# A change to a kernel

A Trainium2 kernel in raw Bass. Each change is traced through the code before it is run; then its result is given, and at the end why.

## The inputs

The reference program's inputs, by name, type and shape:

~~~text
dense_ctx: float32 [1024, 16]
ids: int32 [1024, 39]
tbl_0: float32 [125000, 16]
tbl_1: float32 [1000, 16]
tbl_2: float32 [1250, 16]
tbl_3: float32 [1000, 16]
tbl_4: float32 [1000, 16]
tbl_5: float32 [1000, 16]
tbl_6: float32 [125000, 16]
tbl_7: float32 [1000, 16]
tbl_8: float32 [125000, 16]
tbl_9: float32 [1250, 16]
tbl_10: float32 [12500, 16]
tbl_11: float32 [1000, 16]
tbl_12: float32 [12500, 16]
tbl_13: float32 [125000, 16]
tbl_14: float32 [125000, 16]
tbl_15: float32 [1250, 16]
tbl_16: float32 [1000, 16]
tbl_17: float32 [12500, 16]
tbl_18: float32 [1250, 16]
tbl_19: float32 [12500, 16]
tbl_20: float32 [12500, 16]
tbl_21: float32 [1000, 16]
tbl_22: float32 [1000, 16]
tbl_23: float32 [1250, 16]
tbl_24: float32 [1000, 16]
tbl_25: float32 [1000, 16]
tbl_26: float32 [1000, 16]
tbl_27: float32 [1000, 16]
tbl_28: float32 [1000, 16]
tbl_29: float32 [12500, 16]
tbl_30: float32 [125000, 16]
tbl_31: float32 [1000, 16]
tbl_32: float32 [125000, 16]
tbl_33: float32 [125000, 16]
tbl_34: float32 [1000, 16]
tbl_35: float32 [12500, 16]
tbl_36: float32 [1250, 16]
tbl_37: float32 [125000, 16]
tbl_38: float32 [125000, 16]
W_top1: float32 [272, 512]
b_top1: float32 [512]
W_top2: float32 [512, 256]
b_top2: float32 [256]
W_top3: float32 [256, 1]
L0_rec_w0: float32 [39, 39, 128]
L0_rec_w1: float32 [39, 64, 128]
L0_rec_w2: float32 [39, 64, 128]
L0_rec_b0: float32 [128]
L0_rec_b1: float32 [128]
L0_rec_b2: float32 [128]
~~~

## The kernel

This version passes the check below.

~~~python
from contextlib import ExitStack
import concourse.bass as bass
from concourse import mybir
P = 128
F32 = mybir.dt.float32
I32 = mybir.dt.int32
ALU = mybir.AluOpType
ACT = mybir.ActivationFunctionType
AX = mybir.AxisListType
BATCH, FIELDS, DIM = 1024, 39, 16
SIZE = 128
HALF = SIZE // 2
DENSE, TOP1, TOP2 = 16, 512, 256
BT = P
NBT = BATCH // BT
DT = 4
COLS = DT * BT
TPB = DIM // DT
TILES = NBT * TPB
DELTAS = FIELDS // 2 + 1
REP0 = 3
ROWS0 = REP0 * FIELDS
CH0 = -(-DELTAS // REP0)
LAST0 = (DELTAS - REP0 * (CH0 - 1)) * FIELDS
R, C = 8, 16
NI = -(-FIELDS // R)
NJ = HALF // C
CHK = NI * NJ
PER_STEP = CH0 + 2 * CHK
RING = 6
T_SLOTS = 4
A_SLOTS = 4
def layers_of(step):
    return [(layer, step - layer) for layer in range(3) if 0 <= step - layer < TILES]
def count_of(layer):
    return CH0 if layer == 0 else CHK
def slot_of(layer, c):
    return (c + (0, CH0, CH0 + CHK)[layer]) % RING
def number_products():
    first, back, last, n = {}, {}, {}, 0
    for step in range(TILES + 2):
        for layer, _ in layers_of(step):
            first[step, layer] = n
            for c in range(count_of(layer)):
                s = slot_of(layer, c)
                back[step, layer, c] = n - last[s] if s in last else None
                last[s] = n
                n += 1
    return first, back
FIRST, BACK = number_products()
def known(i):
    return type(i) is int
def tile_exists(i, j, lag):
    return not known(i) or 0 <= TPB * i + j - lag < TILES
def product_number(i, j, layer, c=0):
    if known(i):
        return FIRST[TPB * i + j, layer] + c
    return (i - 1) * (TPB * PER_STEP) + (FIRST[TPB + j, layer] + c)
def product_back(i, j, layer, c):
    return BACK[(TPB * i + j if known(i) else TPB + j), layer, c]
for _s in range(TPB, TPB * (NBT - 1)):
    for _l in range(3):
        assert FIRST[_s, _l] == FIRST[TPB + _s % TPB, _l] + (_s // TPB - 1) * TPB * PER_STEP
        for _c in range(count_of(_l)):
            assert BACK[_s, _l, _c] == BACK[TPB + _s % TPB, _l, _c]
def turn(i, j, lag, slots):
    return i * (TPB // slots) + (j - lag) // slots
def build(nc, tables, ids, ident, w0a, w0b, w1, w2, biases, dense_t, wt1, wt1d, wt2, wt3, out):
    ctx = ExitStack()
    with ctx:
        def sb(name, shape, dt=F32):
            return ctx.enter_context(nc.sbuf_tensor(name, shape, dt))
        def pb(name, shape):
            return ctx.enter_context(nc.psum_tensor(name, shape, F32))
        def sem(name):
            return ctx.enter_context(nc.semaphore(name))
        id_sb = sb("id_sb", [P, P])
        w0_sb = sb("w0_sb", [ROWS0, CH0, SIZE])
        w0b_sb = sb("w0b_sb", [ROWS0, CH0, SIZE])
        w1_sb = sb("w1_sb", [P, CHK, SIZE])
        w2_sb = sb("w2_sb", [P, CHK, SIZE])
        bias_sb = sb("bias_sb", [P, 9])
        dense_sb = sb("dense_sb", [DENSE, BATCH])
        wt1_sb = sb("wt1_sb", [P, 2, TOP1])
        wt1d_sb = sb("wt1d_sb", [DENSE, TOP1])
        wt2_sb = sb("wt2_sb", [P, TOP1 // P, TOP2])
        wt3_sb = sb("wt3_sb", [P, TOP2 // P])
        idx = sb("idx", [P, FIELDS], I32)
        gathered = sb("gathered", [P, FIELDS, DIM])
        emb = sb("emb", [P, DIM, ROWS0])
        x0 = sb("x0", [ROWS0, T_SLOTS, COLS])
        x0_rot = sb("x0_rot", [ROWS0, 2, CH0, COLS])
        x0_spread = sb("x0_spread", [P, A_SLOTS, NI, COLS])
        x1 = sb("x1", [HALF, 2, COLS])
        x2 = sb("x2", [P, 2, COLS])
        x1_spread = sb("x1_spread", [P, 2, NJ, COLS])
        x2_spread = sb("x2_spread", [P, 2, NJ, COLS])
        prod = sb("prod", [P, RING, COLS])
        direct = sb("direct", [P, 4, COLS])
        direct2 = sb("direct2", [P, 2, COLS])
        part = sb("part", [P, 2, BT, TPB])
        pooled = sb("pooled", [P, 2, BT])
        h1 = sb("h1", [P, TOP1 // P, BT])
        h2 = sb("h2", [P, TOP2 // P, BT])
        y = sb("y", [1, BATCH])
        z = [pb(f"z{layer}", [SIZE, COLS]) for layer in range(3)]
        turned = pb("turned", [P, 2, COLS])
        h1_ps = pb("h1_ps", [P, TOP1 // P, BT])
        h2_ps = pb("h2_ps", [P, TOP2 // P, BT])
        y_ps = pb("y_ps", [1, COLS])
        w0_landed = sem("w0_landed")
        w_landed = sem("w_landed")
        bias_landed = sem("bias_landed")
        id_landed = sem("id_landed")
        top_landed = sem("top_landed")
        w0_summed = sem("w0_summed")
        idx_landed = sem("idx_landed")
        rows_free = sem("rows_free")
        ids_there = sem("ids_there")
        rows_gathered = sem("rows_gathered")
        emb_ready = sem("emb_ready")
        tile_turned = sem("tile_turned")
        x0_ready = sem("x0_ready")
        rot_landed = [sem(f"rot_landed{s}") for s in range(2)]
        spread_landed = [sem(f"spread_landed{s}") for s in range(A_SLOTS)]
        x1_spread_landed = [sem(f"x1_spread_landed{s}") for s in range(2)]
        x2_spread_landed = [sem(f"x2_spread_landed{s}") for s in range(2)]
        x0_saved = sem("x0_saved")
        x1_saved = sem("x1_saved")
        x2_saved = sem("x2_saved")
        product_made = sem("product_made")
        product_used = sem("product_used")
        z_done = [sem(f"z{layer}_done") for layer in range(3)]
        x1_ready = sem("x1_ready")
        x2_ready = sem("x2_ready")
        direct_ready = [sem(f"direct{layer}_ready") for layer in range(3)]
        direct_summed = sem("direct_summed")
        direct2_summed = sem("direct2_summed")
        pooled_ready = sem("pooled_ready")
        h1_done = sem("h1_done")
        h1_ready = sem("h1_ready")
        h2_done = sem("h2_done")
        h2_ready = sem("h2_ready")
        y_done = sem("y_done")
        y_ready = sem("y_ready")
        out_written = sem("out_written")
        x0_dram = nc.dram_tensor("x0_dram", (T_SLOTS, 2 * FIELDS, COLS), F32, kind="Internal")
        x1_dram = nc.dram_tensor("x1_dram", (2, HALF, COLS), F32, kind="Internal")
        x2_dram = nc.dram_tensor("x2_dram", (2, HALF, COLS), F32, kind="Internal")
        block = ctx.enter_context(nc.Block())
        @block.sync
        def _(sp):
            sp.dma_start(id_sb[:], ident).then_inc(id_landed, 16)
            sp.dma_start(bias_sb[:], biases).then_inc(bias_landed, 16)
            sp.dma_start(w0_sb[:], w0a).then_inc(w0_landed, 16)
            sp.dma_start(w0b_sb[:], w0b).then_inc(w0_landed, 16)
            sp.dma_start(w1_sb[:], w1).then_inc(w_landed, 16)
            sp.dma_start(w2_sb[:], w2).then_inc(w_landed, 16)
            for dst, src in ((dense_sb, dense_t), (wt1_sb, wt1), (wt1d_sb, wt1d), (wt2_sb, wt2), (wt3_sb, wt3)):
                sp.dma_start(dst[:], src).then_inc(top_landed, 16)
            def save_x0(i, j, lag):
                slot = (j - lag) % T_SLOTS
                sp.wait_ge(x0_ready, TPB * i + j - lag + 1)
                sp.dma_start(x0_dram[slot], x0[0:2 * FIELDS, slot, :]).then_inc(x0_saved, 16)
            def rotate_x0(i, j, lag):
                slot, r_slot = (j - lag) % T_SLOTS, (j - lag) % 2
                sp.wait_ge(x0_saved, 16 * (TPB * i + j - lag + 1))
                for r in range(REP0):
                    chunks = CH0 if r < LAST0 // FIELDS else CH0 - 1
                    src = bass.AP(x0_dram, (slot * 2 * FIELDS + r) * COLS,
                                  [[COLS, FIELDS], [REP0 * COLS, chunks], [1, COLS]])
                    sp.dma_start(x0_rot[r * FIELDS:(r + 1) * FIELDS, r_slot, 0:chunks, :],
                                 src).then_inc(rot_landed[r_slot], 16)
            def spread_x0(i, j, lag):
                slot = (j - lag) % T_SLOTS
                src = bass.AP(x0_dram, slot * 2 * FIELDS * COLS, [[0, C], [NI * COLS, R], [1, NI * COLS]])
                sp.dma_start(x0_spread[:, slot, :, :].rearrange("p i n -> p (i n)"),
                             src).then_inc(spread_landed[slot], 16)
            def save_half(i, j, lag, x, ready, dram, saved):
                slot = (j - lag) % 2
                sp.wait_ge(ready, TPB * i + j - lag + 1)
                sp.dma_start(dram[slot], x[:, slot, :]).then_inc(saved, 16)
            def spread_half(i, j, lag, dram, saved, spread, landed):
                slot = (j - lag) % 2
                sp.wait_ge(saved, 16 * (TPB * i + j - lag + 1))
                src = bass.AP(dram, slot * HALF * COLS, [[NJ * COLS, C], [0, R], [1, NJ * COLS]])
                sp.dma_start(spread[:, slot, :, :].rearrange("p j n -> p (j n)"),
                             src).then_inc(landed[slot], 16)
            def step(i, j):
                if tile_exists(i, j, -1):
                    save_x0(i, j, -1)
                if tile_exists(i, j, 0):
                    save_half(i, j, 0, x1, x1_ready, x1_dram, x1_saved)
                if tile_exists(i, j, -1):
                    rotate_x0(i, j, -1)
                if tile_exists(i, j, 0):
                    spread_half(i, j, 0, x1_dram, x1_saved, x1_spread, x1_spread_landed)
                if tile_exists(i, j, -1):
                    spread_x0(i, j, -1)
                if tile_exists(i, j, 1):
                    save_half(i, j, 1, x2[HALF:P], x2_ready, x2_dram, x2_saved)
                    spread_half(i, j, 1, x2_dram, x2_saved, x2_spread, x2_spread_landed)
            save_x0(0, 0, 0)
            rotate_x0(0, 0, 0)
            spread_x0(0, 0, 0)
            for j in range(TPB):
                step(0, j)
            with sp.Fori(1, NBT - 1) as i:
                for j in range(TPB):
                    step(i, j)
            for j in range(TPB + 1):
                step(NBT - 1, j)
            sp.wait_ge(y_ready, NBT)
            sp.dma_start(out.rearrange("b o -> o b"), y[:]).then_inc(out_written, 16)
            sp.wait_ge(out_written, 16)
        @block.gpsimd
        def _(pool):
            def gather(b):
                if not known(b) or b > 0:
                    pool.wait_ge(emb_ready, REP0 * b)
                    pool.sem_inc(rows_free, 1)
                pool.dma_start(idx[:], ids[b]).then_inc(idx_landed, 16)
                pool.wait_ge(idx_landed, 16 * (b + 1))
                pool.sem_inc(ids_there, 1)
                for f in range(FIELDS):
                    pool.indirect_dma_start(gathered[:, f, :], None, tables[f],
                                            bass.IndirectOffsetOnAxis(idx[:, f:f + 1], 0)
                                            ).then_inc(rows_gathered, 16)
            gather(0)
            with pool.Fori(1, NBT) as b:
                gather(b)
        @block.tensor
        def _(pe):
            def turn_tile(i, j, lag):
                q, bank = (j - lag) % TPB, (j - lag) % 2
                pe.wait_ge(emb_ready, REP0 * (turn(i, j, lag, TPB) + 1))
                if tile_exists(i, j, lag + 2):
                    pe.wait_ge(x0_ready, TPB * i + j - lag - 1)
                for d in range(DT):
                    mm = nc.tensor.transpose(turned[0:ROWS0, bank, d * BT:(d + 1) * BT],
                                             emb[:, q * DT + d, :], id_sb[:])
                mm.then_inc(tile_turned, 1)
            def interact(i, j, layer):
                t = TPB * i + j - layer
                if tile_exists(i, j, layer + 1):
                    pe.wait_ge(direct_ready[layer], t)
                    if layer < 2:
                        pe.wait_ge((x1_ready, x2_ready)[layer], t)
                for c in range(count_of(layer)):
                    rows, w = P, (w0_sb, w1_sb, w2_sb)[layer]
                    if layer == 0:
                        rows = ROWS0 if c < CH0 - 1 else LAST0
                    pe.wait_ge(product_made, product_number(i, j, layer, c) + 1)
                    mm = nc.tensor.matmul(z[layer][:], w[0:rows, c, :], prod[0:rows, slot_of(layer, c), :],
                                          start=(c == 0), stop=(c == count_of(layer) - 1))
                    mm.then_inc(product_used, 1)
                pe.wait_ge(product_used, product_number(i, j, layer, count_of(layer)))
                pe.sem_inc(z_done[layer], 1)
            def top1(b):
                pe.wait_ge(pooled_ready, 2 * (b + 1))
                if not known(b) or b > 0:
                    pe.wait_ge(h1_ready, 4 * b)
                for m in range(TOP1 // P):
                    for k in range(2):
                        nc.tensor.matmul(h1_ps[:, m, :], wt1_sb[:, k, m * P:(m + 1) * P], pooled[:, k, :],
                                         start=(k == 0), stop=False)
                    mm = nc.tensor.matmul(h1_ps[:, m, :], wt1d_sb[:, m * P:(m + 1) * P],
                                          dense_sb[:, bass.ds(b * BT, BT)], start=False, stop=True)
                mm.then_inc(h1_done, 1)
            def top2(b):
                pe.wait_ge(h1_ready, 4 * (b + 1))
                if not known(b) or b > 0:
                    pe.wait_ge(h2_ready, 2 * b)
                for m in range(TOP2 // P):
                    for k in range(TOP1 // P):
                        mm = nc.tensor.matmul(h2_ps[:, m, :], wt2_sb[:, k, m * P:(m + 1) * P], h1[:, k, :],
                                              start=(k == 0), stop=(k == TOP1 // P - 1))
                mm.then_inc(h2_done, 1)
            def top3(b):
                pe.wait_ge(h2_ready, 2 * (b + 1))
                if not known(b) or b > 0:
                    pe.wait_ge(y_ready, b)
                for k in range(TOP2 // P):
                    mm = nc.tensor.matmul(y_ps[:, 0:BT], wt3_sb[:, k:k + 1], h2[:, k, :],
                                          start=(k == 0), stop=(k == TOP2 // P - 1))
                mm.then_inc(y_done, 1)
            def step(i, j):
                top = (not known(i) or i > 0)
                if tile_exists(i, j, 0):
                    interact(i, j, 0)
                if tile_exists(i, j, -2):
                    turn_tile(i, j, -2)
                if top and j == 3:
                    top3(i - 1)
                if tile_exists(i, j, 1):
                    interact(i, j, 1)
                if top and j == 2:
                    top1(i - 1)
                if tile_exists(i, j, 2):
                    interact(i, j, 2)
                if top and j == 2:
                    top2(i - 1)
            pe.wait_ge(id_landed, 16)
            turn_tile(0, 0, 0)
            turn_tile(0, 1, 0)
            pe.wait_ge(w0_summed, 1)
            pe.wait_ge(w_landed, 32)
            pe.wait_ge(top_landed, 80)
            for j in range(TPB):
                step(0, j)
            with pe.Fori(1, NBT - 1) as i:
                for j in range(TPB):
                    step(i, j)
            for j in range(TPB + 2):
                if j < TPB:
                    step(NBT - 1, j)
                elif j == TPB:
                    interact(NBT - 1, j, 1)
                    interact(NBT - 1, j, 2)
                else:
                    interact(NBT - 1, j, 2)
            top1(NBT - 1)
            top2(NBT - 1)
            top3(NBT - 1)
        @block.vector
        def _(dve):
            def products(i, j, layer):
                lag = layer
                if layer == 0:
                    dve.wait_ge(rot_landed[j % 2], 16 * REP0 * (turn(i, j, 0, 2) + 1))
                else:
                    a = (j - lag) % A_SLOTS
                    dve.wait_ge(spread_landed[a], 16 * (turn(i, j, lag, A_SLOTS) + 1))
                    b = (j - lag) % 2
                    landed = (x1_spread_landed, x2_spread_landed)[layer - 1][b]
                    dve.wait_ge(landed, 16 * (turn(i, j, lag, 2) + 1))
                for c in range(count_of(layer)):
                    back = product_back(i, j, layer, c)
                    if back is not None:
                        dve.wait_ge(product_used, product_number(i, j, layer, c) - back + 1)
                    if layer == 0:
                        rows = ROWS0 if c < CH0 - 1 else LAST0
                        left, right = x0[0:rows, j % T_SLOTS, :], x0_rot[0:rows, j % 2, c, :]
                    else:
                        rows = P
                        spread = (x1_spread, x2_spread)[layer - 1]
                        left, right = x0_spread[:, a, c // NJ, :], spread[:, b, c % NJ, :]
                    nc.vector.tensor_tensor(prod[0:rows, slot_of(layer, c), :], left, right,
                                            ALU.mult).then_inc(product_made, 1)
            def sum_direct(i, j):
                t = TPB * i + j - 2
                dve.wait_ge(direct_ready[0], t + 1)
                dve.wait_ge(direct_ready[1], t + 1)
                nc.vector.tensor_reduce(part[:, 0, :, (j - 2) % TPB],
                                        direct[:, (j - 2) % 4, :].rearrange("p (d b) -> p b d", d=DT),
                                        AX.X, ALU.add).then_inc(direct_summed, 1)
            def sum_direct2(i, j):
                t = TPB * i + j - 3
                dve.wait_ge(direct_ready[2], t + 1)
                nc.vector.tensor_reduce(part[:, 1, :, (j - 3) % TPB],
                                        direct2[:, (j - 3) % 2, :].rearrange("p (d b) -> p b d", d=DT),
                                        AX.X, ALU.add).then_inc(direct2_summed, 1)
            def pool_batch_tile(b, layer01):
                if layer01:
                    dve.wait_ge(direct_summed, TPB * (b + 1))
                else:
                    dve.wait_ge(direct2_summed, TPB * (b + 1))
                if not known(b) or b > 0:
                    dve.wait_ge(h1_done, b)
                k = 0 if layer01 else 1
                nc.vector.tensor_reduce(pooled[:, k, :], part[:, k, :, :],
                                        AX.X, ALU.add).then_inc(pooled_ready, 1)
            def step(i, j):
                top = (not known(i) or i > 0)
                if tile_exists(i, j, 0):
                    products(i, j, 0)
                if tile_exists(i, j, 2):
                    sum_direct(i, j)
                    if j == 1 and top:
                        pool_batch_tile(i - 1, True)
                if tile_exists(i, j, 3):
                    sum_direct2(i, j)
                    if j == 2 and top:
                        pool_batch_tile(i - 1, False)
                if tile_exists(i, j, 1):
                    products(i, j, 1)
                if tile_exists(i, j, 2):
                    products(i, j, 2)
            dve.wait_ge(w0_landed, 32)
            nc.vector.tensor_tensor(w0_sb[:], w0_sb[:], w0b_sb[:], ALU.add).then_inc(w0_summed, 1)
            for j in range(TPB):
                step(0, j)
            with dve.Fori(1, NBT - 1) as i:
                for j in range(TPB):
                    step(i, j)
            for j in range(TPB):
                step(NBT - 1, j)
            last = NBT - 1
            sum_direct(last, 4)
            sum_direct2(last, 4)
            products(last, 4, 1)
            products(last, 4, 2)
            sum_direct(last, 5)
            pool_batch_tile(last, True)
            sum_direct2(last, 5)
            products(last, 5, 2)
            sum_direct2(last, 6)
            pool_batch_tile(last, False)
        @block.scalar
        def _(act):
            def leave(i, j, layer):
                t, jt = TPB * i + j - layer, j - layer
                act.wait_ge(z_done[layer], t + 1)
                zl, b = z[layer], bias_sb[:, layer:layer + 1]
                if layer == 2:
                    nc.scalar.activation(direct2[:, jt % 2, :], zl[:], ACT.Relu,
                                         bias=b).then_inc(direct_ready[2], 1)
                    return
                on = slice(0, HALF) if layer == 0 else slice(HALF, P)
                stay = slice(HALF, P) if layer == 0 else slice(0, HALF)
                x, ready = ((x1, x1_ready), (x2, x2_ready))[layer]
                nc.scalar.activation(x[on, jt % 2, :], zl[on, :], ACT.Relu,
                                     bias=b[on, :]).then_inc(ready, 1)
                nc.scalar.activation(direct[stay, jt % 4, :], zl[stay, :], ACT.Relu,
                                     bias=b[stay, :]).then_inc(direct_ready[layer], 1)
            def order_rows(b):
                act.wait_ge(rows_gathered, 16 * FIELDS * (b + 1))
                if not known(b) or b > 0:
                    act.wait_ge(tile_turned, TPB * b)
                for r in range(REP0):
                    nc.scalar.copy(emb[:, :, r * FIELDS:(r + 1) * FIELDS],
                                   gathered[:].rearrange("p f d -> p d f")).then_inc(emb_ready, 1)
            def take_x0(i, j, lag):
                t = TPB * i + j - lag
                act.wait_ge(tile_turned, t + 1)
                nc.scalar.copy(x0[:, (j - lag) % T_SLOTS, :],
                               turned[0:ROWS0, (j - lag) % 2, :]).then_inc(x0_ready, 1)
            def relu_top(b, src, dst, chunks, done, ready, col, read, reads):
                act.wait_ge(done, b + 1)
                if not known(b) or b > 0:
                    act.wait_ge(read, reads * b)
                for m in range(chunks):
                    nc.scalar.activation(dst[:, m, :], src[:, m, :], ACT.Relu,
                                         bias=bias_sb[:, col + m:col + m + 1]).then_inc(ready, 1)
            def relu_top1(b):
                relu_top(b, h1_ps, h1, TOP1 // P, h1_done, h1_ready, 3, h2_done, 1)
            def relu_top2(b):
                relu_top(b, h2_ps, h2, TOP2 // P, h2_done, h2_ready, 3 + TOP1 // P, y_done, 1)
            def take_y(b):
                act.wait_ge(y_done, b + 1)
                nc.scalar.copy(y[:, bass.ds(b * BT, BT)], y_ps[:, 0:BT]).then_inc(y_ready, 1)
            def step(i, j):
                top = (not known(i) or i > 0)
                if tile_exists(i, j, 0):
                    leave(i, j, 0)
                if tile_exists(i, j, -2):
                    take_x0(i, j, -2)
                if j == 1 and (not known(i) or i < NBT - 1):
                    order_rows(i + 1)
                if top and j == 3:
                    take_y(i - 1)
                if tile_exists(i, j, 1):
                    leave(i, j, 1)
                if top and j == 2:
                    relu_top1(i - 1)
                if tile_exists(i, j, 2):
                    leave(i, j, 2)
                if top and j == 2:
                    relu_top2(i - 1)
            act.wait_ge(bias_landed, 16)
            order_rows(0)
            take_x0(0, 0, 0)
            take_x0(0, 1, 0)
            for j in range(TPB):
                step(0, j)
            with act.Fori(1, NBT - 1) as i:
                for j in range(TPB):
                    step(i, j)
            last = NBT - 1
            for j in range(TPB):
                step(last, j)
            leave(last, 4, 1)
            leave(last, 4, 2)
            leave(last, 5, 2)
            relu_top1(last)
            relu_top2(last)
            take_y(last)
def kernel(**inputs):
    import numpy as np
    import concourse.bacc as bacc
    from concourse.bass_utils import run_bass_kernel_spmd
    given = {k: np.asarray(v) for k, v in inputs.items()}
    w0 = given["L0_rec_w0"]
    w0a = np.zeros((ROWS0, CH0, SIZE), w0.dtype)
    w0b = np.zeros((ROWS0, CH0, SIZE), w0.dtype)
    h = np.arange(FIELDS)
    for delta in range(DELTAS):
        rows, c = slice(delta % REP0 * FIELDS, (delta % REP0 + 1) * FIELDS), delta // REP0
        w0a[rows, c] = w0[h, (h + delta) % FIELDS]
        if delta:
            w0b[rows, c] = w0[(h + delta) % FIELDS, h]
    def spread_weights(w):
        padded = np.zeros((R * NI, HALF, SIZE), w.dtype)
        padded[:FIELDS] = w
        return padded.reshape(R, NI, C, NJ, SIZE).transpose(2, 0, 1, 3, 4).reshape(P, CHK, SIZE)
    def swap(w, axis):
        return np.concatenate([w.take(range(HALF, SIZE), axis), w.take(range(HALF), axis)], axis)
    def columns(v):
        return v.reshape(-1, P).T
    t1 = given["W_top1"]
    arrays = {
        "ids": given["ids"].reshape(NBT, BT, FIELDS),
        "ident": np.eye(P, dtype=np.float32),
        "w0a": w0a,
        "w0b": w0b,
        "w1": spread_weights(swap(given["L0_rec_w1"], 2)),
        "w2": spread_weights(given["L0_rec_w2"]),
        "biases": np.concatenate([columns(v) for v in (given["L0_rec_b0"], swap(given["L0_rec_b1"], 0),
                                                       given["L0_rec_b2"], given["b_top1"], given["b_top2"])], 1),
        "dense_t": given["dense_ctx"].T,
        "wt1": np.stack([np.concatenate([t1[HALF:2 * HALF], t1[:HALF]]), t1[P:2 * P]], 1),
        "wt1d": t1[2 * P:],
        "wt2": given["W_top2"].reshape(TOP1 // P, P, TOP2).transpose(1, 0, 2),
        "wt3": given["W_top3"].reshape(TOP2 // P, P).T,
    }
    for f in range(FIELDS):
        arrays[f"tbl_{f}"] = given[f"tbl_{f}"]
    arrays = {k: np.ascontiguousarray(v) for k, v in arrays.items()}
    nc = bacc.Bacc("TRN2", target_bir_lowering=False, num_devices=1)
    aps = {k: nc.dram_tensor(k, v.shape, mybir.dt.from_np(v.dtype), kind="ExternalInput").ap()
           for k, v in arrays.items()}
    out = nc.dram_tensor("out", (BATCH, 1), F32, kind="ExternalOutput").ap()
    tables = [aps.pop(f"tbl_{f}") for f in range(FIELDS)]
    build(nc, tables, out=out, **aps)
    r = run_bass_kernel_spmd(nc, [arrays], core_ids=[0])
    return r.results[0]["out"]
~~~

## The check

Each version is built for the chip and then run in the instruction-level simulator with its race detector on. The run must end, and the outputs must be finite and agree with the reference within bounds. A version can fail by a data race, a semaphore race, a deadlock, NaN or inf, wrong values, a read of memory that it has not written, or a refusal by the build. The simulator fills memory that was never written with NaN and refuses most reads of bytes that still belong to an earlier tile.

## Change 1, to the kernel above

~~~diff
--- before.py
+++ after.py
@@ -3,6 +3,7 @@
 from concourse import mybir
 P = 128
 F32 = mybir.dt.float32
+F32R = mybir.dt.float32r
 I32 = mybir.dt.int32
 ALU = mybir.AluOpType
 ACT = mybir.ActivationFunctionType
@@ -21,51 +22,70 @@
 REP0 = 3
 ROWS0 = REP0 * FIELDS
 CH0 = -(-DELTAS // REP0)
-LAST0 = (DELTAS - REP0 * (CH0 - 1)) * FIELDS
 R, C = 8, 16
 NI = -(-FIELDS // R)
 NJ = HALF // C
 CHK = NI * NJ
-PER_STEP = CH0 + 2 * CHK
-RING = 6
+PAIR = 2
+GROUPS = (-(-CH0 // PAIR), CHK // PAIR, CHK // PAIR)
+PLACE0 = (0, GROUPS[0], GROUPS[0] + GROUPS[1])
+PER_STEP = sum(GROUPS)
+SPLIT = (1, 3, 5, 7)
+NSPLIT = len(SPLIT)
+LO_LAG = 2
+RING = 4
+PARTS = 2
 T_SLOTS = 4
 A_SLOTS = 4
+assert PER_STEP % RING == 0 and NSPLIT % PARTS == 0 and CHK % PAIR == 0 and NJ % PAIR == 0
+WHOLE_CHUNKS = [c for c in range(CHK) if c // PAIR not in SPLIT]
+SPLIT_CHUNKS = [c for c in range(CHK) if c // PAIR in SPLIT]
+def chunks_of(layer, g):
+    return range(PAIR * g, min(PAIR * g + PAIR, CH0 if layer == 0 else CHK))
+def is_split(layer, g):
+    return layer > 0 and g in SPLIT
+def slot_of(layer, g):
+    return (PLACE0[layer] + g) % RING
 def layers_of(step):
     return [(layer, step - layer) for layer in range(3) if 0 <= step - layer < TILES]
-def count_of(layer):
-    return CH0 if layer == 0 else CHK
-def slot_of(layer, c):
-    return (c + (0, CH0, CH0 + CHK)[layer]) % RING
-def number_products():
-    first, back, last, n = {}, {}, {}, 0
+def number_groups():
+    t = {k: {} for k in ("number", "split", "whole_held", "split_held", "part_held")}
+    slots, parts, n = {}, [], 0
     for step in range(TILES + 2):
         for layer, _ in layers_of(step):
-            first[step, layer] = n
-            for c in range(count_of(layer)):
-                s = slot_of(layer, c)
-                back[step, layer, c] = n - last[s] if s in last else None
-                last[s] = n
+            for g in range(GROUPS[layer]):
+                at, slot = (step, layer, g), slot_of(layer, g)
+                t["number"][at], t["split"][at] = n, len(parts)
+                if slot in slots:
+                    kind, number = slots[slot]
+                    t[kind][at] = number
+                slots[slot] = ("whole_held", n)
+                if is_split(layer, g):
+                    if len(parts) >= PARTS:
+                        t["part_held"][at] = parts[-PARTS]
+                    slots[slot] = ("split_held", len(parts))
+                    parts.append(n)
                 n += 1
-    return first, back
-FIRST, BACK = number_products()
+    return t
+TABLE = number_groups()
+GROWTH = {k: TPB * (2 * NSPLIT if k in ("split", "split_held") else PER_STEP) for k in TABLE}
+for _k in TABLE:
+    for _s, _l, _g in TABLE["number"]:
+        if 2 * TPB <= _s < TPB * (NBT - 1):
+            _now, _then = TABLE[_k].get((_s, _l, _g)), TABLE[_k].get((_s - TPB, _l, _g))
+            assert _now == (None if _then is None else _then + GROWTH[_k])
 def known(i):
     return type(i) is int
 def tile_exists(i, j, lag):
     return not known(i) or 0 <= TPB * i + j - lag < TILES
-def product_number(i, j, layer, c=0):
+def look_up(table, i, j, layer, g=0):
     if known(i):
-        return FIRST[TPB * i + j, layer] + c
-    return (i - 1) * (TPB * PER_STEP) + (FIRST[TPB + j, layer] + c)
-def product_back(i, j, layer, c):
-    return BACK[(TPB * i + j if known(i) else TPB + j), layer, c]
-for _s in range(TPB, TPB * (NBT - 1)):
-    for _l in range(3):
-        assert FIRST[_s, _l] == FIRST[TPB + _s % TPB, _l] + (_s // TPB - 1) * TPB * PER_STEP
-        for _c in range(count_of(_l)):
-            assert BACK[_s, _l, _c] == BACK[TPB + _s % TPB, _l, _c]
+        return TABLE[table].get((TPB * i + j, layer, g))
+    first = TABLE[table].get((TPB + j, layer, g))
+    return None if first is None else (i - 1) * GROWTH[table] + first
 def turn(i, j, lag, slots):
     return i * (TPB // slots) + (j - lag) // slots
-def build(nc, tables, ids, ident, w0a, w0b, w1, w2, biases, dense_t, wt1, wt1d, wt2, wt3, out):
+def build(nc, tables, ids, ident, w0a, w0b, w1, w2, w1s, w2s, biases, dense_t, wt1, wt1d, wt2, wt3, out):
     ctx = ExitStack()
     with ctx:
         def sb(name, shape, dt=F32):
@@ -76,9 +96,10 @@
             return ctx.enter_context(nc.semaphore(name))
         id_sb = sb("id_sb", [P, P])
         w0_sb = sb("w0_sb", [ROWS0, CH0, SIZE])
-        w0b_sb = sb("w0b_sb", [ROWS0, CH0, SIZE])
-        w1_sb = sb("w1_sb", [P, CHK, SIZE])
-        w2_sb = sb("w2_sb", [P, CHK, SIZE])
+        w1_sb = sb("w1_sb", [P, len(WHOLE_CHUNKS), SIZE])
+        w2_sb = sb("w2_sb", [P, len(WHOLE_CHUNKS), SIZE])
+        w_hi = sb("w_hi", [P, 2, len(SPLIT_CHUNKS), SIZE], F32R)
+        w_lo = sb("w_lo", [P, 2, len(SPLIT_CHUNKS), SIZE], F32R)
         bias_sb = sb("bias_sb", [P, 9])
         dense_sb = sb("dense_sb", [DENSE, BATCH])
         wt1_sb = sb("wt1_sb", [P, 2, TOP1])
@@ -89,13 +110,19 @@
         gathered = sb("gathered", [P, FIELDS, DIM])
         emb = sb("emb", [P, DIM, ROWS0])
         x0 = sb("x0", [ROWS0, T_SLOTS, COLS])
-        x0_rot = sb("x0_rot", [ROWS0, 2, CH0, COLS])
+        x0_rot = sb("x0_rot", [ROWS0, CH0, COLS])
         x0_spread = sb("x0_spread", [P, A_SLOTS, NI, COLS])
-        x1 = sb("x1", [HALF, 2, COLS])
-        x2 = sb("x2", [P, 2, COLS])
-        x1_spread = sb("x1_spread", [P, 2, NJ, COLS])
+        x1 = sb("x1", [HALF, COLS])
+        x2 = sb("x2", [P, COLS])
+        x1_spread = sb("x1_spread", [P, NJ, COLS])
         x2_spread = sb("x2_spread", [P, 2, NJ, COLS])
-        prod = sb("prod", [P, RING, COLS])
+        prod = sb("prod", [P, RING, PAIR, COLS])
+        hi = sb("hi", [P, PARTS, PAIR, COLS], F32R)
+        lo = sb("lo", [P, PARTS, PAIR, COLS], F32R)
+        flat = prod[:].rearrange("p r c n -> p (r c n)")
+        n_split = len(SPLIT_CHUNKS) * SIZE
+        stage = flat[:, 0:2 * n_split].rearrange("p (l c n) -> p l c n", l=2, n=SIZE)
+        w0b_sb = flat[0:ROWS0, 2 * n_split:2 * n_split + CH0 * SIZE].rearrange("p (c n) -> p c n", n=SIZE)
         direct = sb("direct", [P, 4, COLS])
         direct2 = sb("direct2", [P, 2, COLS])
         part = sb("part", [P, 2, BT, TPB])
@@ -113,7 +140,10 @@
         bias_landed = sem("bias_landed")
         id_landed = sem("id_landed")
         top_landed = sem("top_landed")
+        stage_landed = sem("stage_landed")
+        hi_weights = sem("hi_weights")
         w0_summed = sem("w0_summed")
+        lo_weights = sem("lo_weights")
         idx_landed = sem("idx_landed")
         rows_free = sem("rows_free")
         ids_there = sem("ids_there")
@@ -121,15 +151,17 @@
         emb_ready = sem("emb_ready")
         tile_turned = sem("tile_turned")
         x0_ready = sem("x0_ready")
-        rot_landed = [sem(f"rot_landed{s}") for s in range(2)]
+        rot_landed = sem("rot_landed")
         spread_landed = [sem(f"spread_landed{s}") for s in range(A_SLOTS)]
-        x1_spread_landed = [sem(f"x1_spread_landed{s}") for s in range(2)]
+        x1_spread_landed = sem("x1_spread_landed")
         x2_spread_landed = [sem(f"x2_spread_landed{s}") for s in range(2)]
         x0_saved = sem("x0_saved")
         x1_saved = sem("x1_saved")
         x2_saved = sem("x2_saved")
-        product_made = sem("product_made")
-        product_used = sem("product_used")
+        group_made = sem("group_made")
+        hi_made = sem("hi_made")
+        lo_made = sem("lo_made")
+        group_used = sem("group_used")
         z_done = [sem(f"z{layer}_done") for layer in range(3)]
         x1_ready = sem("x1_ready")
         x2_ready = sem("x2_ready")
@@ -153,7 +185,9 @@
             sp.dma_start(id_sb[:], ident).then_inc(id_landed, 16)
             sp.dma_start(bias_sb[:], biases).then_inc(bias_landed, 16)
             sp.dma_start(w0_sb[:], w0a).then_inc(w0_landed, 16)
-            sp.dma_start(w0b_sb[:], w0b).then_inc(w0_landed, 16)
+            sp.dma_start(w0b_sb, w0b).then_inc(w0_landed, 16)
+            sp.dma_start(stage[:, 0], w1s).then_inc(stage_landed, 16)
+            sp.dma_start(stage[:, 1], w2s).then_inc(stage_landed, 16)
             sp.dma_start(w1_sb[:], w1).then_inc(w_landed, 16)
             sp.dma_start(w2_sb[:], w2).then_inc(w_landed, 16)
             for dst, src in ((dense_sb, dense_t), (wt1_sb, wt1), (wt1d_sb, wt1d), (wt2_sb, wt2), (wt3_sb, wt3)):
@@ -163,43 +197,39 @@
                 sp.wait_ge(x0_ready, TPB * i + j - lag + 1)
                 sp.dma_start(x0_dram[slot], x0[0:2 * FIELDS, slot, :]).then_inc(x0_saved, 16)
             def rotate_x0(i, j, lag):
-                slot, r_slot = (j - lag) % T_SLOTS, (j - lag) % 2
+                slot = (j - lag) % T_SLOTS
                 sp.wait_ge(x0_saved, 16 * (TPB * i + j - lag + 1))
                 for r in range(REP0):
-                    chunks = CH0 if r < LAST0 // FIELDS else CH0 - 1
                     src = bass.AP(x0_dram, (slot * 2 * FIELDS + r) * COLS,
-                                  [[COLS, FIELDS], [REP0 * COLS, chunks], [1, COLS]])
-                    sp.dma_start(x0_rot[r * FIELDS:(r + 1) * FIELDS, r_slot, 0:chunks, :],
-                                 src).then_inc(rot_landed[r_slot], 16)
+                                  [[COLS, FIELDS], [REP0 * COLS, CH0], [1, COLS]])
+                    sp.dma_start(x0_rot[r * FIELDS:(r + 1) * FIELDS, :, :], src).then_inc(rot_landed, 16)
             def spread_x0(i, j, lag):
                 slot = (j - lag) % T_SLOTS
                 src = bass.AP(x0_dram, slot * 2 * FIELDS * COLS, [[0, C], [NI * COLS, R], [1, NI * COLS]])
                 sp.dma_start(x0_spread[:, slot, :, :].rearrange("p i n -> p (i n)"),
                              src).then_inc(spread_landed[slot], 16)
             def save_half(i, j, lag, x, ready, dram, saved):
-                slot = (j - lag) % 2
                 sp.wait_ge(ready, TPB * i + j - lag + 1)
-                sp.dma_start(dram[slot], x[:, slot, :]).then_inc(saved, 16)
+                sp.dma_start(dram[(j - lag) % 2], x).then_inc(saved, 16)
             def spread_half(i, j, lag, dram, saved, spread, landed):
-                slot = (j - lag) % 2
                 sp.wait_ge(saved, 16 * (TPB * i + j - lag + 1))
-                src = bass.AP(dram, slot * HALF * COLS, [[NJ * COLS, C], [0, R], [1, NJ * COLS]])
-                sp.dma_start(spread[:, slot, :, :].rearrange("p j n -> p (j n)"),
-                             src).then_inc(landed[slot], 16)
+                src = bass.AP(dram, (j - lag) % 2 * HALF * COLS, [[NJ * COLS, C], [0, R], [1, NJ * COLS]])
+                sp.dma_start(spread.rearrange("p j n -> p (j n)"), src).then_inc(landed, 16)
             def step(i, j):
                 if tile_exists(i, j, -1):
                     save_x0(i, j, -1)
                 if tile_exists(i, j, 0):
-                    save_half(i, j, 0, x1, x1_ready, x1_dram, x1_saved)
+                    save_half(i, j, 0, x1[:], x1_ready, x1_dram, x1_saved)
                 if tile_exists(i, j, -1):
                     rotate_x0(i, j, -1)
-                if tile_exists(i, j, 0):
-                    spread_half(i, j, 0, x1_dram, x1_saved, x1_spread, x1_spread_landed)
-                if tile_exists(i, j, -1):
                     spread_x0(i, j, -1)
                 if tile_exists(i, j, 1):
                     save_half(i, j, 1, x2[HALF:P], x2_ready, x2_dram, x2_saved)
-                    spread_half(i, j, 1, x2_dram, x2_saved, x2_spread, x2_spread_landed)
+                if tile_exists(i, j, 0):
+                    spread_half(i, j, 0, x1_dram, x1_saved, x1_spread, x1_spread_landed)
+                if tile_exists(i, j, 1):
+                    spread_half(i, j, 1, x2_dram, x2_saved, x2_spread[:, (j - 1) % 2],
+                                x2_spread_landed[(j - 1) % 2])
             save_x0(0, 0, 0)
             rotate_x0(0, 0, 0)
             spread_x0(0, 0, 0)
@@ -246,15 +276,30 @@
                     pe.wait_ge(direct_ready[layer], t)
                     if layer < 2:
                         pe.wait_ge((x1_ready, x2_ready)[layer], t)
-                for c in range(count_of(layer)):
-                    rows, w = P, (w0_sb, w1_sb, w2_sb)[layer]
-                    if layer == 0:
-                        rows = ROWS0 if c < CH0 - 1 else LAST0
-                    pe.wait_ge(product_made, product_number(i, j, layer, c) + 1)
-                    mm = nc.tensor.matmul(z[layer][:], w[0:rows, c, :], prod[0:rows, slot_of(layer, c), :],
-                                          start=(c == 0), stop=(c == count_of(layer) - 1))
-                    mm.then_inc(product_used, 1)
-                pe.wait_ge(product_used, product_number(i, j, layer, count_of(layer)))
+                w, rows = (w0_sb, w1_sb, w2_sb)[layer], ROWS0 if layer == 0 else P
+                for g in range(GROUPS[layer]):
+                    if is_split(layer, g):
+                        part = SPLIT.index(g) % PARTS
+                        for c in chunks_of(layer, g):
+                            k, n = c % PAIR, SPLIT_CHUNKS.index(c)
+                            if k == 0:
+                                pe.wait_ge(hi_made, look_up("split", i, j, layer, g) + 1)
+                            nc.tensor.matmul(z[layer][:], w_lo[:, layer - 1, n, :], hi[:, part, k, :],
+                                             start=False, stop=False)
+                            nc.tensor.matmul(z[layer][:], w_hi[:, layer - 1, n, :], hi[:, part, k, :],
+                                             start=False, stop=False)
+                            if k == 0:
+                                pe.wait_ge(lo_made, look_up("split", i, j, layer, g) + 1)
+                            mm = nc.tensor.matmul(z[layer][:], w_hi[:, layer - 1, n, :], lo[:, part, k, :],
+                                                  start=False, stop=False)
+                    else:
+                        pe.wait_ge(group_made, look_up("number", i, j, layer, g) + 1)
+                        for c in chunks_of(layer, g):
+                            n = c if layer == 0 else WHOLE_CHUNKS.index(c)
+                            mm = nc.tensor.matmul(z[layer][:], w[0:rows, n, :], prod[0:rows, slot_of(layer, g), c % PAIR, :],
+                                                  start=(c == 0), stop=(g == GROUPS[layer] - 1 and c == chunks_of(layer, g)[-1]))
+                    mm.then_inc(group_used, 1)
+                pe.wait_ge(group_used, look_up("number", i, j, layer) + GROUPS[layer])
                 pe.sem_inc(z_done[layer], 1)
             def top1(b):
                 pe.wait_ge(pooled_ready, 2 * (b + 1))
@@ -290,10 +335,10 @@
                     interact(i, j, 0)
                 if tile_exists(i, j, -2):
                     turn_tile(i, j, -2)
+                if tile_exists(i, j, 1):
+                    interact(i, j, 1)
                 if top and j == 3:
                     top3(i - 1)
-                if tile_exists(i, j, 1):
-                    interact(i, j, 1)
                 if top and j == 2:
                     top1(i - 1)
                 if tile_exists(i, j, 2):
@@ -304,6 +349,7 @@
             turn_tile(0, 0, 0)
             turn_tile(0, 1, 0)
             pe.wait_ge(w0_summed, 1)
+            pe.wait_ge(lo_weights, 1)
             pe.wait_ge(w_landed, 32)
             pe.wait_ge(top_landed, 80)
             for j in range(TPB):
@@ -324,29 +370,47 @@
             top3(NBT - 1)
         @block.vector
         def _(dve):
+            def lo_part(i, j, layer, g):
+                part = SPLIT.index(g) % PARTS
+                dve.wait_ge(hi_made, look_up("split", i, j, layer, g) + 1)
+                nc.vector.tensor_tensor(lo[:, part], prod[:, slot_of(layer, g)], hi[:, part],
+                                        ALU.subtract).then_inc(lo_made, 1)
             def products(i, j, layer):
                 lag = layer
                 if layer == 0:
-                    dve.wait_ge(rot_landed[j % 2], 16 * REP0 * (turn(i, j, 0, 2) + 1))
+                    dve.wait_ge(rot_landed, 16 * REP0 * (TPB * i + j + 1))
                 else:
                     a = (j - lag) % A_SLOTS
                     dve.wait_ge(spread_landed[a], 16 * (turn(i, j, lag, A_SLOTS) + 1))
-                    b = (j - lag) % 2
-                    landed = (x1_spread_landed, x2_spread_landed)[layer - 1][b]
-                    dve.wait_ge(landed, 16 * (turn(i, j, lag, 2) + 1))
-                for c in range(count_of(layer)):
-                    back = product_back(i, j, layer, c)
-                    if back is not None:
-                        dve.wait_ge(product_used, product_number(i, j, layer, c) - back + 1)
+                    if layer == 1:
+                        dve.wait_ge(x1_spread_landed, 16 * (TPB * i + j - lag + 1))
+                        spread = x1_spread
+                    else:
+                        dve.wait_ge(x2_spread_landed[(j - lag) % 2], 16 * (turn(i, j, lag, 2) + 1))
+                        spread = x2_spread[:, (j - lag) % 2]
+                for g in range(GROUPS[layer]):
+                    whole, split = look_up("whole_held", i, j, layer, g), look_up("split_held", i, j, layer, g)
+                    if whole is not None:
+                        dve.wait_ge(group_used, whole + 1)
+                    if split is not None:
+                        dve.wait_ge(lo_made, split + 1)
+                    c0, n = chunks_of(layer, g)[0], len(chunks_of(layer, g))
                     if layer == 0:
-                        rows = ROWS0 if c < CH0 - 1 else LAST0
-                        left, right = x0[0:rows, j % T_SLOTS, :], x0_rot[0:rows, j % 2, c, :]
+                        rows = ROWS0
+                        left, right = x0[:, j % T_SLOTS:j % T_SLOTS + 1, :], x0_rot[:, c0:c0 + n, :]
                     else:
                         rows = P
-                        spread = (x1_spread, x2_spread)[layer - 1]
-                        left, right = x0_spread[:, a, c // NJ, :], spread[:, b, c % NJ, :]
-                    nc.vector.tensor_tensor(prod[0:rows, slot_of(layer, c), :], left, right,
-                                            ALU.mult).then_inc(product_made, 1)
+                        left, right = x0_spread[:, a, c0 // NJ:c0 // NJ + 1, :], spread[:, c0 % NJ:c0 % NJ + n, :]
+                    nc.vector.tensor_tensor(prod[0:rows, slot_of(layer, g), 0:n, :],
+                                            left.to_broadcast([rows, n, COLS]), right,
+                                            ALU.mult).then_inc(group_made, 1)
+                    if is_split(layer, g - LO_LAG):
+                        lo_part(i, j, layer, g - LO_LAG)
+                    if layer == 1 and g == 4:
+                        sums(i, j)
+                for g in range(GROUPS[layer] - LO_LAG, GROUPS[layer]):
+                    if is_split(layer, g):
+                        lo_part(i, j, layer, g)
             def sum_direct(i, j):
                 t = TPB * i + j - 2
                 dve.wait_ge(direct_ready[0], t + 1)
@@ -370,10 +434,8 @@
                 k = 0 if layer01 else 1
                 nc.vector.tensor_reduce(pooled[:, k, :], part[:, k, :, :],
                                         AX.X, ALU.add).then_inc(pooled_ready, 1)
-            def step(i, j):
-                top = (not known(i) or i > 0)
-                if tile_exists(i, j, 0):
-                    products(i, j, 0)
+            def sums(i, j):
+                top = not known(i) or i > 0
                 if tile_exists(i, j, 2):
                     sum_direct(i, j)
                     if j == 1 and top:
@@ -382,12 +444,15 @@
                     sum_direct2(i, j)
                     if j == 2 and top:
                         pool_batch_tile(i - 1, False)
-                if tile_exists(i, j, 1):
-                    products(i, j, 1)
-                if tile_exists(i, j, 2):
-                    products(i, j, 2)
+            def step(i, j):
+                for layer in range(3):
+                    if tile_exists(i, j, layer):
+                        products(i, j, layer)
             dve.wait_ge(w0_landed, 32)
-            nc.vector.tensor_tensor(w0_sb[:], w0_sb[:], w0b_sb[:], ALU.add).then_inc(w0_summed, 1)
+            nc.vector.tensor_tensor(w0_sb[:], w0_sb[:], w0b_sb, ALU.add).then_inc(w0_summed, 1)
+            dve.wait_ge(hi_weights, 1)
+            nc.vector.tensor_tensor(w_lo[:], stage, w_hi[:], ALU.subtract).then_inc(lo_weights, 1)
+            dve.wait_ge(lo_weights, 1)
             for j in range(TPB):
                 step(0, j)
             with dve.Fori(1, NBT - 1) as i:
@@ -396,18 +461,21 @@
             for j in range(TPB):
                 step(NBT - 1, j)
             last = NBT - 1
-            sum_direct(last, 4)
-            sum_direct2(last, 4)
-            products(last, 4, 1)
-            products(last, 4, 2)
-            sum_direct(last, 5)
+            step(last, TPB)
+            sum_direct(last, TPB + 1)
+            step(last, TPB + 1)
             pool_batch_tile(last, True)
-            sum_direct2(last, 5)
-            products(last, 5, 2)
-            sum_direct2(last, 6)
+            sum_direct2(last, TPB + 1)
+            sum_direct2(last, TPB + 2)
             pool_batch_tile(last, False)
         @block.scalar
         def _(act):
+            def hi_part(i, j, layer, g):
+                held = look_up("part_held", i, j, layer, g)
+                act.wait_ge(group_made, look_up("number", i, j, layer, g) + 1)
+                if held is not None:
+                    act.wait_ge(group_used, held + 1)
+                nc.scalar.copy(hi[:, SPLIT.index(g) % PARTS], prod[:, slot_of(layer, g)]).then_inc(hi_made, 1)
             def leave(i, j, layer):
                 t, jt = TPB * i + j - layer, j - layer
                 act.wait_ge(z_done[layer], t + 1)
@@ -418,8 +486,10 @@
                     return
                 on = slice(0, HALF) if layer == 0 else slice(HALF, P)
                 stay = slice(HALF, P) if layer == 0 else slice(0, HALF)
-                x, ready = ((x1, x1_ready), (x2, x2_ready))[layer]
-                nc.scalar.activation(x[on, jt % 2, :], zl[on, :], ACT.Relu,
+                x, ready, saved = ((x1, x1_ready, x1_saved), (x2, x2_ready, x2_saved))[layer]
+                if tile_exists(i, j, layer + 1):
+                    act.wait_ge(saved, 16 * t)
+                nc.scalar.activation(x[on, :], zl[on, :], ACT.Relu,
                                      bias=b[on, :]).then_inc(ready, 1)
                 nc.scalar.activation(direct[stay, jt % 4, :], zl[stay, :], ACT.Relu,
                                      bias=b[stay, :]).then_inc(direct_ready[layer], 1)
@@ -450,23 +520,33 @@
                 act.wait_ge(y_done, b + 1)
                 nc.scalar.copy(y[:, bass.ds(b * BT, BT)], y_ps[:, 0:BT]).then_inc(y_ready, 1)
             def step(i, j):
-                top = (not known(i) or i > 0)
-                if tile_exists(i, j, 0):
-                    leave(i, j, 0)
-                if tile_exists(i, j, -2):
-                    take_x0(i, j, -2)
-                if j == 1 and (not known(i) or i < NBT - 1):
-                    order_rows(i + 1)
-                if top and j == 3:
-                    take_y(i - 1)
-                if tile_exists(i, j, 1):
-                    leave(i, j, 1)
-                if top and j == 2:
-                    relu_top1(i - 1)
-                if tile_exists(i, j, 2):
-                    leave(i, j, 2)
-                if top and j == 2:
-                    relu_top2(i - 1)
+                top = not known(i) or i > 0
+                for layer in range(3):
+                    for g in range(GROUPS[layer]):
+                        if is_split(layer, g) and tile_exists(i, j, layer):
+                            hi_part(i, j, layer, g)
+                        place = PLACE0[layer] + g
+                        if place == RING - 1:
+                            if tile_exists(i, j, 3):
+                                leave(i, j - 1, 2)
+                            if top and j == 3:
+                                relu_top2(i - 1)
+                        if place == PLACE0[1] + RING - 1:
+                            if tile_exists(i, j, 0):
+                                leave(i, j, 0)
+                            if tile_exists(i, j, -2):
+                                take_x0(i, j, -2)
+                            if j == 1 and (not known(i) or i < NBT - 1):
+                                order_rows(i + 1)
+                        if place == PLACE0[2] + RING - 1:
+                            if tile_exists(i, j, 1):
+                                leave(i, j, 1)
+                            if top and j == 2:
+                                relu_top1(i - 1)
+                            if top and j == 3:
+                                take_y(i - 1)
+            act.wait_ge(stage_landed, 32)
+            nc.scalar.copy(w_hi[:], stage).then_inc(hi_weights, 1)
             act.wait_ge(bias_landed, 16)
             order_rows(0)
             take_x0(0, 0, 0)
@@ -479,9 +559,9 @@
             last = NBT - 1
             for j in range(TPB):
                 step(last, j)
-            leave(last, 4, 1)
-            leave(last, 4, 2)
-            leave(last, 5, 2)
+            step(last, TPB)
+            step(last, TPB + 1)
+            leave(last, TPB + 1, 2)
             relu_top1(last)
             relu_top2(last)
             take_y(last)
@@ -508,13 +588,17 @@
     def columns(v):
         return v.reshape(-1, P).T
     t1 = given["W_top1"]
+    w1 = spread_weights(swap(given["L0_rec_w1"], 2))
+    w2 = spread_weights(given["L0_rec_w2"])
     arrays = {
         "ids": given["ids"].reshape(NBT, BT, FIELDS),
         "ident": np.eye(P, dtype=np.float32),
         "w0a": w0a,
         "w0b": w0b,
-        "w1": spread_weights(swap(given["L0_rec_w1"], 2)),
-        "w2": spread_weights(given["L0_rec_w2"]),
+        "w1": w1[:, WHOLE_CHUNKS],
+        "w2": w2[:, WHOLE_CHUNKS],
+        "w1s": w1[:, SPLIT_CHUNKS],
+        "w2s": w2[:, SPLIT_CHUNKS],
         "biases": np.concatenate([columns(v) for v in (given["L0_rec_b0"], swap(given["L0_rec_b1"], 0),
                                                        given["L0_rec_b2"], given["b_top1"], given["b_top2"])], 1),
         "dense_t": given["dense_ctx"].T,
~~~

### Trace

1. Hunks in order.
 - Constants: layer 0 always uses 117 rows; groups of PAIR=2, GROUPS=(4,10,10), PLACE0=(0,4,14), PER_STEP=24, RING=4, PARTS=2, SPLIT=(1,3,5,7).
 - Tables: `number_groups`, `look_up`, GROWTH.
 - Buffers: x0_rot, x1, x2's slots and x1_spread become single; `w_hi`, `w_lo`, `hi`, `lo` in F32R; `stage` and `w0b_sb` alias `prod`.
 - Semaphores: group_made, hi_made, lo_made, group_used, stage_landed, hi_weights, lo_weights; rot_landed and x1_spread_landed become single.
 - SP: step reordered, CH0 chunks for every r.
 - PE: split groups use three matmuls per chunk; top3 moved after layer 1.
 - DVE: paired products, `lo_part` two groups late, sums at layer 1 g==4, new tail.
 - ACT: `hi_part`, leaves at fixed places, waits on saved.
 - Host: w1s and w2s.

2. Space. In bytes per partition: id 512, w0 3584, w1+w2 12288, w_hi+w_lo 16384, bias 36, dense 4096, wt1 4096, wt1d 2048, wt2 4096, wt3 8, idx 156, gathered 2496, emb 7488, x0 8192, x0_rot 14336, x0_spread 40960, x1+x2 4096, x1_spread 8192, x2_spread 16384, prod 16384, hi+lo 16384, direct 8192, direct2 4096, part 4096, pooled 1024, h1+h2 3072, y 4096. The sum is 206792, against about 208 KiB = 212992. It fits with about 6,000 bytes left.

3. Aliases. `flat` has 4096 columns; stage takes 0:2048 and w0b 2048:2944. Can a product overwrite them early? ACT waits stage_landed 32 and copies w_hi; DVE waits hi_weights and makes w_lo, then `dve.wait_ge(lo_weights, 1)` precedes every product. The w0 sum is earlier on DVE, a strict FIFO queue. PE waits w0_summed and lo_weights before its first matmul.

4. Layer 0 with 117 rows. DELTAS=20, CH0=7, so block r=2 of chunk 6 is delta 20. Its source rows reach 2+18+38=58, below 78, all saved. Host weights there are zero, so finite times zero adds nothing. Group 3 has one chunk, and both DVE and PE touch only pair entry 0.

5. Tables. A step has 24 groups and 8 splits, so growth per batch tile is 96 and 32, matching GROWTH. The assert compares steps 8..27 with four steps before, and `look_up` bases on steps 4..7. DVE, ACT and PE all walk step, layer, group in the same order, so group_made, hi_made and group_used counts agree.

6. prod reuse. Does a split slot get overwritten while ACT or DVE still reads? Layer 1 g=1 is place 5, slot 1; g=5 is place 9, slot 1, with `split_held`, so it waits `lo_made`. That subtraction waited on hi_made, so both readers are finished, and PE reads hi/lo rather than prod. g=4 at place 8 reuses place 4, whole, and waits group_used. `lo_part` for 1,3,5,7 is issued after products 3,5,7,9, before the reuse of its slot needs it for g=1,3,5 (at g+4) and for g=7 (next layer).

7. hi/lo reuse. The split k copy waits group_used of split k-2, whose increment is on the last of its matmuls. `lo_part` waits hi_made k+1, so it inherits that. A split group has two full 128-row chunks, hence no unwritten read. F32R operands are both written as F32R by ACT or DVE, and the matmul pairs F32R with F32R. start is set only at c==0, group 0, which is whole; stop is at g=9, whole.

8. Single x0_rot. At step s SP writes tile s+1 while DVE reads tile s. Before `rotate_x0`, `save_half(i, j, 0, ...)` waits x1_ready s+1, which follows z_done[0] and all layer 0 matmuls of step s. The reads are over. The wait 48*(s+1) on rot_landed cannot be met by tile s+1's DMAs, which are issued later.

9. Single x1_spread. Tile s is written at SP step s, while layer 1 of step s reads tile s-1. The moved `save_half(i, j, 1, ...)` waits x2_ready s, after z_done[1] of step s, and the spread follows it. At step 0 there is no earlier reader. At step 32 tile 32 does not exist.

10. Single x1, x2. `act.wait_ge(saved, 16 * t)` guards tile t's write against tile t-1's save. SP issues save t only after ready t+1, so no other increment fills that wait. The DRAM slots %2: tile t's save follows layer 0 (or 1) of a step whose earlier layer already waited on tile t-2's spread. x0_spread slot (s+1)%4 was read by layer 2 of step s-1, before layer 0 of step s, which SP has seen through x1_ready. x0_dram's old tile s-3 landed in its spread before layer 1 of step s-2; x0_ready s+2 follows layer 0 of step s-1.

11. Deadlock. ACT step s: place 3 leaves layer 2 of step s-1, needing nothing later. Place 5 hi(1,1), place 7 hi(1,3), then leave 0 and take_x0; PE turns the tile before interact 1. Place 17 does hi(2,3), then leave 1, and at j=2 relu_top1. That last needs h1_done from PE's top1, which precedes interact 2 and needs pooled from DVE's sums in layer 1. No cycle. PE's split g needs lo_made, after product g+2, whose slot needs place g-2 only. DVE's sums need direct_ready[1] s-1, from ACT step s-1, and direct_ready[2] s-2, from place 3 of step s.
 top3 at j=3 after interact 1 needs relu_top2, place 3 of the same ACT step; take_y at place 17 needs top3, before interact 2. top2 at j=2 has relu_top1 behind it.

12. direct and direct2. leave(i,-1,2) at j=0 gives t=4i-3, slot -3%2=1, equal to sum_direct2's slot. Tile s-3 overwrites s-5, summed in DVE step s-2, before layer 2 of step s-1. direct's four slots leave more distance.

13. Tail. DVE step 32 sums tiles 30 and 29; then sum_direct 31 needs ACT's leave(1) of tile 31 in ACT step 32, which depends only on DVE work already issued. Step 33 makes layer 2 of tile 31; then sum_direct2 30 and 31 follow ACT's leaves in step 33 and after it. part slots 0..3 are full before pooling.

14. Precision. Split groups add w_lo·hi + w_hi·hi + w_hi·lo, dropping only lo·lo, which is small. Chunk indices match host lists: 12 whole, 8 split, and each pair shares c//4.

15. Nothing found fails. The riskiest new access is SP's overwrite of the single x1_spread, closed by the x2_ready wait now placed before it. What remains is builder acceptance of the F32R operands and the broadcast. The forecast is a pass.

Verdict before the run: it passes the check (chance of passing: 84 in 100).

### Result

The version passed the check.

## Why change 1 passed

A near version failed with a data race:

~~~text
RaceCondition: Single-core race (core 0)
READ(part) without proper synchronization with prior op WRITE(part) which is DVE instruction #1106, but this READ is only synchronized with DVE instructions through #1105.
Prior Instruction I-3557 : DVE TensorReduce wait:S[direct2_ready]>=32 out=[dt.float32@part_set+515:[[1024, 128], [4, 128]]] in=[dt.float32@direct2_set+512:[[1024, 128], [1, 128], [128, 4]]] op=AluOpType.add axis=AxisListType.X  update:S[direct2_summed]++1
[cut]
~~~

From that version to this one:

~~~diff
--- before.py
+++ after.py
@@ -464,5 +464,4 @@
             step(last, TPB)
             sum_direct(last, TPB + 1)
-            sum_direct2(last, TPB)
             step(last, TPB + 1)
             pool_batch_tile(last, True)
~~~

The easiest place to break was the new DVE tail. Part of its summing is now hidden in `products`, through `if layer == 1 and g == 4: sums(i, j)`. `step(last, TPB)` therefore already sums direct2 tile 29. `step(last, TPB + 1)` has no layer 1 (28+5-1=32), so it sums nothing, and the two explicit `sum_direct2` calls add tiles 30 and 31. That makes exactly 32 increments for `dve.wait_ge(direct2_summed, TPB * (b + 1))`, which is 32 at b=7.

The near version also has `sum_direct2(last, TPB)`, a second sum of tile 29. Tile 29 then leaves the count at 31, tile 30 makes it 32 and tile 31 makes it 33. The pooling wait is met one sum early. The message names that sum: `S[direct2_ready]>=32` is tile 31, and `part_set+515` is 512+3, its slot 3. Its synchronization ends at #1105, likely tile 30's sum; the unprotected read is likely `pool_batch_tile(last, False)`.

The deciding count comes from the code. The message shows that queue order on DVE does not cover the read. The Trainium skill's VectorE page agrees: the drain does not make a same-engine read-after-write safe. The near version on a chip: not run.

The trace in hindsight. The forecast was right. One clause of step 10 is loose: the wait on tile t-2's spread is not in an earlier layer of the same step. It is in the step before: layer 1 for x1 and layer 2 for x2. The reuse is still safe. Step 13 decided the tail: it places direct2 tile 29 in DVE step 32 and tiles 30 and 31 after it. It did not count `direct2_summed` against the pooling wait. That count is 30 after tile 29 and 32 after tile 31, and the near version turns on it. Steps 8 to 10 close the single-buffer reuse with the `x1_ready`, `x2_ready` and `saved` waits. The result settles step 15's open doubt about builder acceptance of the F32R operands and the broadcast. It also shows that the buffers, 206792 bytes by step 2's count, fit, and that the run in the simulator has no deadlock.

To carry over. When summing moves into a helper that unrolled tail code also calls, count every increment of its semaphore through the last tile: one duplicate lets an absolute-count wait pass before the last write, even on the same VectorE queue.
